# A change to a kernel

A Trainium2 kernel in Tile. Each change is traced through the code before it is run; then its result is given, and at the end why.

## The inputs

From the reference program:

~~~python
kernel_name = 'mk_decoder_preln_d1_seqx_r4_af1ab0'
~~~

The reference program's inputs, by name, type and shape:

~~~text
x: float32 [2, 512, 1024]
ctx_4096: float32 [2, 1024, 1024]
L0_attn_w_qkv: float32 [1536, 1024]
L0_attn_b_qkv: float32 [1536]
L0_attn_w_o: float32 [1024, 1024]
L0_attn_b_o: float32 [1024]
L0_xattn_x1_scale: float32 [1]
L0_xattn_x1_zp: float32 [1]
L0_xattn_x2_scale: float32 [1]
L0_xattn_x2_zp: float32 [1]
L0_ffn_W_org: float32 [1024, 1024]
L0_ffn_lora_down: float32 [8, 1024, 64]
L0_ffn_lora_up: float32 [8, 64, 1024]
L0_ffn_lora_keys: float32 [8, 128]
L0_ffn_Wq: float32 [128, 1024]
~~~

## The kernel

This version passes the check below.

~~~python
import heapq
import math
from contextlib import ExitStack
import concourse.bass as bass
import concourse.tile as tile
from concourse import mybir
from concourse.masks import make_identity
from concourse._compat import with_exitstack
F32 = mybir.dt.float32
BF16 = mybir.dt.bfloat16
AF = mybir.ActivationFunctionType
ALU = mybir.AluOpType
AX = mybir.AxisListType
P = 128
B, S, D = 2, 512, 1024
NH, NKV, HD = 32, 8, 32
CTX = 1024
E, R = 8, 64
KD = 128
NT = S // P
NK = D // P
NC = NH * HD // P
KV = NKV * HD
EPS = 1e-5
QMIN, QMAX = 0.0, 255.0
ROUND = 1.5 * 2.0**23
MASKED = -1e20
BIG = 3.0e38
HALF = 128.0
IN_ORDER = {
    getattr(mybir.EngineType, n) for n in ('PE', 'DVE', 'Activation', 'Pool')
}
RING = 12
SLOT_S = (1.3, 1.9, 2.5, 3.1)
SLOT_T = (2.2, 0.7, 0.5, 0.2)
FILL_1 = 131.0
FILL_2 = 165.0
@with_exitstack
def kernel_body(
    ctx: ExitStack,
    tc: tile.TileContext,
    x: bass.AP,
    cx: bass.AP,
    wqT: bass.AP,
    wkvT: bass.AP,
    bqk: bass.AP,
    bv: bass.AP,
    woT: bass.AP,
    bo: bass.AP,
    qp: bass.AP,
    worgT: bass.AP,
    down: bass.AP,
    up: bass.AP,
    keysT: bass.AP,
    wqfT: bass.AP,
    cos: bass.AP,
    sin: bass.AP,
    out: bass.AP,
):
    nc = tc.nc
    ctx.enter_context(tc.manual_schedule(engines=IN_ORDER))
    stack = ctx.enter_context(ExitStack())
    pool = lambda name, bufs, on=stack, **kw: on.enter_context(tc.tile_pool(name=name, bufs=bufs, **kw))
    PSUM = bass.MemoryType.PSUM
    const = pool("const", 1)
    ring = pool("ring", RING)
    act = pool("act", 3)
    xres = pool("xres", 1)
    xnp = pool("xn", 2)
    small = pool("small", 2)
    ps_mm = pool("ps_mm", 3, space=PSUM)
    attn = ExitStack()
    kvp = pool("kv", 2, attn)
    qtp = pool("qt", 8, attn)
    rope = pool("rope", 2, attn)
    ptp = pool("pt", 1, attn)
    msp = pool("ms", 3, attn)
    ps_sc = pool("ps_sc", 1, attn, space=PSUM)
    ps_pv = pool("ps_pv", 1, attn, space=PSUM)
    def constant(shape, name, dtype=F32):
        return const.tile(shape, dtype, tag=name, name=name)
    def load_x(dst, i):
        nc.sync.dma_start(dst, x[i * P : (i + 1) * P, :])
    xt = [xres.tile([P, D], F32, tag=f"x{t}", name=f"x0_{t}") for t in range(NT)]
    for t in range(NT):
        load_x(xt[t], t)
    bqk_sb = constant([P, NC + 2], "bqk_sb")
    nc.scalar.dma_start(bqk_sb, bqk)
    bv_sb = constant([P, KV], "bv_sb")
    nc.scalar.dma_start(bv_sb, bv.broadcast_to([P, KV]))
    cos_sb = constant([P, S], "cos_sb")
    nc.scalar.dma_start(cos_sb, cos)
    sin_sb = constant([P, S], "sin_sb")
    nc.scalar.dma_start(sin_sb, sin)
    qp_sb = constant([P, 4], "qp_sb")
    nc.scalar.dma_start(qp_sb, qp.broadcast_to([P, 4]))
    keys_sb = constant([P, E], "keys_sb")
    nc.scalar.dma_start(keys_sb, keysT)
    ident = constant([P, P], "ident")
    make_identity(nc, ident)
    identb = constant([P, P], "identb", BF16)
    nc.vector.tensor_copy(identb, ident)
    ones = constant([P, P], "ones")
    nc.gpsimd.memset(ones, 1.0)
    onesb = constant([P, P], "onesb", BF16)
    nc.gpsimd.memset(onesb, 1.0)
    power = constant([P, 1], "power")
    nc.gpsimd.memset(power, -0.5)
    mask = constant([P, S], "mask", BF16)
    nc.gpsimd.memset(mask, 0.0)
    nc.gpsimd.affine_select(
        out=mask[:, S - P :],
        in_=mask[:, S - P :],
        compare_op=ALU.is_ge,
        fill=MASKED,
        base=0,
        pattern=[[-1, P]],
        channel_multiplier=1,
    )
    spread = constant([P, P], "spread", BF16)
    nc.gpsimd.memset(spread, 1.0)
    for sign, base in ((1, -3), (-1, 5)):
        nc.gpsimd.affine_select(
            out=spread,
            in_=spread,
            compare_op=ALU.is_ge,
            fill=0.0,
            base=base,
            pattern=[[-32 * sign, 4], [0, 32]],
            channel_multiplier=sign,
        )
    terms = []
    for i in range(2):
        m = constant([P, NT, 4, 32], f"terms{i}", BF16)
        nc.gpsimd.memset(m, 0.0)
        terms.append(m)
    inv_s = constant([P, 2], "inv_s")
    nc.vector.reciprocal(inv_s[:, 0:1], qp_sb[:, 0:1])
    nc.vector.reciprocal(inv_s[:, 1:2], qp_sb[:, 2:3])
    z_off = constant([P, 2], "z_off")
    for w in range(2):
        nc.vector.tensor_scalar(
            z_off[:, w : w + 1], qp_sb[:, 2 * w + 1 : 2 * w + 2], -1.0, HALF, ALU.mult, ALU.add
        )
    s12 = constant([P, 1], "s12")
    nc.vector.tensor_tensor(s12, qp_sb[:, 0:1], qp_sb[:, 2:3], ALU.mult)
    zs = constant([P, 2], "zs")
    nc.vector.tensor_scalar(zs, z_off, s12, None, ALU.mult)
    zz = constant([P, 1], "zz")
    nc.vector.tensor_scalar(zz, z_off[:, 0:1], zs[:, 1:2], float(CTX), ALU.mult, ALU.mult)
    def load_tiles(src, name, cols, per, width):
        rows = src.shape[0]
        tiles = []
        for j in range(rows // P // per):
            w = ring.tile([P, per, width], F32, tag="w", name=f"{name}{j}")
            nc.sync.dma_start(
                w, src[j * per * P : (j + 1) * per * P, cols].rearrange("(c p) n -> p c n", p=P)
            )
            tiles.append(w)
        return lambda k: tiles[k // per][:, k % per, :]
    def load_rows(src, name):
        n = src.shape[1]
        return load_tiles(src, name, slice(0, n), 1024 // n, n)
    turn = [0]
    def evacuate(dst, src):
        turn[0] += 1
        if turn[0] % 2 and "x1" in done:
            nc.scalar.copy(dst, src)
        else:
            nc.vector.tensor_copy(dst, src)
    def moments(src, name):
        st = small.tile([P, 2, 6], F32, tag="bnst", name=f"st_{name}")
        for h in range(2):
            nc.vector.bn_stats(st[:, h, :], src[:, h * 512 : (h + 1) * 512])
        mv = small.tile([P, 2], F32, tag="mv", name=f"mv_{name}")
        nc.vector.bn_aggr(mv, st.rearrange("p a b -> p (a b)"))
        rstd = small.tile([P, 1], F32, tag="rstd", name=f"rstd_{name}")
        nc.vector.tensor_scalar(rstd, mv[:, 1:2], EPS, None, ALU.add)
        nc.gpsimd.tensor_tensor(rstd, rstd, power, ALU.pow)
        return mv[:, 0:1], rstd
    def normal(dst, src, mean, rstd):
        nc.vector.tensor_scalar(dst, src, mean, rstd, ALU.subtract, ALU.mult)
    def transpose_f32(dst, t, src, name):
        for g in range(NK // 4):
            ps = ps_mm.tile([P, 4, P], F32, tag="mm", name=f"tr_{name}_{g}")
            for j in range(4):
                k = 4 * g + j
                nc.tensor.transpose(ps[:, j, :], src[:, k * P : (k + 1) * P], ident)
                yield 0.11
            evacuate(dst[:, 4 * g : 4 * g + 4, t * P : (t + 1) * P], ps)
    now = [0.0]
    count = [0]
    due = []
    done = set()
    def after(us, fn):
        count[0] += 1
        heapq.heappush(due, (now[0] + us, count[0], fn))
    def tick(us):
        now[0] += us
        while due and due[0][0] <= now[0]:
            heapq.heappop(due)[2]()
    def settle():
        while due:
            heapq.heappop(due)[2]()
    queue = []
    credit = [0.0]
    at = [0]
    def step():
        key, gen = queue[0]
        try:
            us = next(gen)
            credit[0] -= us
            tick(us)
        except StopIteration:
            queue.pop(0)
            if key[0] != "q" and key[0] != "k":
                done.add(key)
    def may_start():
        key = queue[0][0]
        if key == ("post", 0):
            return at[0] > NC
        return key[0] != "q" or key[1] < at[0] + NC - 1
    def fill(us):
        credit[0] += us
        while queue and credit[0] > 0 and may_start():
            step()
    def need(key):
        while key not in done:
            if any(k == key for k, _ in queue):
                step()
            else:
                heapq.heappop(due)[2]()
    side = []
    free = [False]
    def piece(fn, key=None):
        side.append((fn, key))
        if free[0]:
            side_work(1)
    def side_work(n):
        for _ in range(n):
            if side:
                fn, key = side.pop(0)
                fn()
                if key:
                    done.add(key)
    def force(key):
        while key not in done:
            side_work(1)
    swap = [i ^ 1 for i in range(32)]
    xT, kTs, vs, qTs = {}, {}, {}, {}
    def rotate(dst, ps, bias_col, key):
        name = "_".join(map(str, key))
        raw = rope.tile([P, S], F32, tag="raw", name=f"raw_{name}")
        nc.scalar.activation(raw, ps, AF.Identity, bias=bqk_sb[:, bias_col : bias_col + 1])
        def turn_pairs():
            sh = rope.tile([P, S], F32, tag="sh", name=f"sh_{name}", bufs=1)
            nc.vector.stream_shuffle(sh, raw, swap)
            nc.gpsimd.tensor_tensor(raw, raw, cos_sb, ALU.mult)
            nc.vector.tensor_tensor(sh, sh, sin_sb, ALU.mult)
            def add():
                nc.vector.tensor_tensor(dst, raw, sh, ALU.add)
                done.add(key)
            after(2.2, add)
        after(0.9, turn_pairs)
    def g_project(dst, b, w, bias_col, key):
        ps = ps_mm.tile([P, S], F32, tag="mm", name="pj_" + "_".join(map(str, key)))
        for k in range(NK):
            nc.tensor.matmul(ps, w(k), xT[b][:, k, :], start=(k == 0), stop=(k == NK - 1))
            yield 0.86
        rotate(dst, ps, bias_col, key)
    def g_k(b):
        kTs[b] = kvp.tile([P, 2, S], F32, tag="kT", name=f"kT{b}")
        for c in range(2):
            yield from g_project(kTs[b][:, c, :], b, wk[c], NC + c, ("k", b, c))
    def g_q(b, c):
        qTs[b, c] = qtp.tile([P, S], F32, tag="qT", name=f"qT{b}_{c}")
        yield from g_project(qTs[b, c], b, wq[c], c, ("q", b * NC + c))
    def g_v(b, tiles=range(NT)):
        if b not in vs:
            vs[b] = kvp.tile([P, NT, KV], F32, tag="v", name=f"v{b}")
        for t in tiles:
            ps = ps_mm.tile([P, KV], F32, tag="mm", name=f"v_{b}_{t}")
            for k in range(NK):
                nc.tensor.matmul(
                    ps, xT[b][:, k, t * P : (t + 1) * P], wv(k), start=(k == 0), stop=(k == NK - 1)
                )
                yield 0.43
            nc.vector.tensor_tensor(vs[b][:, t, :], ps, bv_sb, ALU.add)
    wvs = load_tiles(wkvT, "wv", slice(KV, 2 * KV), 4, KV)
    wv = wvs
    wk = [load_tiles(wkvT, f"wk{c}_", slice(c * P, (c + 1) * P), NK, P) for c in range(2)]
    wq = [load_tiles(wqT, f"wq{c}_", slice(c * P, (c + 1) * P), NK, P) for c in range(NC)]
    x1_raw = act.tile([P, NT, D], F32, tag="act", name="x1_raw")
    for t in range(NT):
        load_x(x1_raw[:, t, :], NT + t)
    def load_bo(name):
        t = xnp.tile([P, D], F32, tag="xn", name=name)
        nc.scalar.dma_start(t, bo.broadcast_to([P, D]))
        return t
    def run(gen):
        for us in gen:
            tick(us)
    xT[0] = act.tile([P, NK, S], F32, tag="act", name="xT0")
    for t in range(NT):
        xn = xnp.tile([P, D], F32, tag="xn", name=f"xn_a{t}")
        normal(xn, xt[t], *moments(xt[t], f"a{t}"))
        run(transpose_f32(xT[0], t, xn, f"a{t}"))
        run(g_v(0, [t]))
    run(g_k(0))
    bo_sb = load_bo("bo0")
    for t in range(NT):
        mean, rstd = moments(x1_raw[:, t, :], f"a{NT + t}")
        nc.gpsimd.tensor_tensor(xt[t], xt[t], bo_sb, ALU.add)
        normal(x1_raw[:, t, :], x1_raw[:, t, :], mean, rstd)
        if t % 2:
            run(g_q(0, t // 2))
    def g_x1():
        xT[1] = act.tile([P, NK, S], F32, tag="act", name="xT1")
        for t in range(NT):
            yield from transpose_f32(xT[1], t, x1_raw[:, t, :], f"a{NT + t}")
    scale = 1.0 / math.sqrt(HD)
    stats, mT, pts, pvs, oT = {}, {}, {}, {}, {}
    def row(s):
        return slice(32 * s, 32 * s + 32)
    def scores(g, t):
        b, c = divmod(g, NC)
        klen = (t + 1) * P
        if g not in stats:
            stats[g] = small.tile([P, NT, 4, 2], F32, tag="stats", name=f"stats{g}")
        sc = ps_sc.tile([P, 4, S], F32, tag="sc", name=f"sc{g}_{t}")
        for s in range(4):
            nc.tensor.matmul(
                sc[:, s, :klen],
                qTs[b, c][row(s), t * P : (t + 1) * P],
                kTs[b][row(s), c // 4, :klen],
                start=True,
                stop=True,
            )
        tick(0.2 + 0.86 * klen / S)
        for s in range(4):
            ms = msp.tile([P, S], F32, tag="ms", name=f"ms{g}_{t}_{s}")
            least = stats[g][:, t, s, 0:1]
            nc.vector.tensor_tensor_reduce(
                out=ms[:, :klen],
                in0=sc[:, s, :klen],
                in1=mask[:, S - klen :],
                scale=-scale,
                scalar=BIG,
                op0=ALU.add,
                op1=ALU.min,
                accum_out=least,
            )
            nc.scalar.activation(
                ms[:, :klen],
                ms[:, :klen],
                AF.Exp,
                bias=least,
                scale=-1.0,
                accum_out=stats[g][:, t, s, 1:2],
            )
    def split(g):
        st = stats.pop(g)
        nc.vector.reciprocal(st[:, :, :, 1], st[:, :, :, 1])
        nc.gpsimd.tensor_scalar(st[:, :, :, 0], st[:, :, :, 0], 1.0 / scale, None, ALU.mult)
        term = terms[g % 2][:, :, :, 0:6].rearrange("p t s (w i) -> p t s w i", i=3)
        nc.gpsimd.tensor_copy(term[..., 0], st)
        nc.gpsimd.tensor_tensor(st, st, term[..., 0], ALU.subtract)
        nc.gpsimd.tensor_copy(term[..., 1], st)
        nc.gpsimd.tensor_tensor(term[..., 2], st, term[..., 1], ALU.subtract)
    def turn_terms(g):
        ps = ps_mm.tile([P, NT, P], BF16, tag="mm", name=f"tm{g}")
        for t in range(NT):
            nc.tensor.transpose(
                ps[:, t, :], terms[g % 2][:, t, :, :].rearrange("p a b -> p (a b)"), identb
            )
        mT[g] = small.tile([P, S], BF16, tag="mT", name=f"mT{g}")
        nc.scalar.copy(mT[g], ps.rearrange("p a b -> p (a b)"))
        tick(0.3)
    def weights(g, kb):
        b, c = divmod(g, NC)
        n = S - kb * P
        sc = ps_sc.tile([P, 4, S], F32, tag="sc", name=f"st{g}_{kb}")
        for s in range(4):
            nc.tensor.matmul(
                sc[:, s, :n],
                kTs[b][row(s), c // 4, kb * P : (kb + 1) * P],
                qTs[b, c][row(s), kb * P :],
                start=True,
                stop=False,
            )
        for s in range(4):
            nc.tensor.matmul(
                sc[:, s, :n],
                onesb[32 * s : 32 * s + 3, :],
                mT[g][32 * s : 32 * s + 3, kb * P :],
                start=False,
                stop=True,
            )
        tick(0.2 + 1.1 * n / S)
        pt = ptp.tile([P, 4, n], F32, tag=f"pt{kb}", name=f"pt{g}_{kb}")
        nc.scalar.activation(pt, sc[:, :, :n], AF.Exp, scale=scale)
        nc.gpsimd.affine_select(
            out=pt[:, :, :P],
            in_=pt[:, :, :P],
            compare_op=ALU.is_ge,
            fill=0.0,
            base=0,
            pattern=[[0, 4], [1, P]],
            channel_multiplier=-1,
        )
        pts[g, kb] = pt
    def attend(g, kb):
        b, c = divmod(g, NC)
        if kb == 0:
            pvs[g] = ps_pv.tile([P, S], F32, tag="pv", name=f"pv{g}")
        pt = pts.pop((g, kb))
        for s in range(4):
            h = 4 * (c // 4) + s
            nc.tensor.matmul(
                pvs[g][row(s), kb * P :],
                vs[b][:, kb, h * HD : (h + 1) * HD],
                pt[:, s, :],
                start=(kb == 0),
                stop=(kb == NT - 1),
            )
        tick(0.3 + 0.86 * (S - kb * P) / S)
        if kb == NT - 1:
            if c == 0:
                oT[b] = act.tile([P, NC, S], F32, tag="act", name=f"oT{b}")
            inv = ps_mm.tile([P, S], F32, tag="mm", name=f"inv{g}")
            nc.tensor.matmul(inv, spread, mT.pop(g), start=True, stop=True)
            tick(0.3)
            inv_sb = small.tile([P, S], F32, tag="inv", name=f"inv_sb{g}", bufs=1)
            nc.scalar.copy(inv_sb, inv)
            pv = pvs.pop(g)
            after(0.8, lambda: nc.vector.tensor_tensor(oT[b][:, c, :], pv, inv_sb, ALU.mult))
    q1T, x3T, q2, corr, xs, hs = {}, {}, {}, {}, {}, {}
    row_sum = {}
    def load_ctx(b, on, width, dst):
        parts = [(k, c) for k in range(CTX // P) for c in range(0, D, width)]
        raws = {}
        def load(i):
            k, c = parts[i]
            raws[i] = on[0].tile([P, width], F32, tag=on[1], name=f"ctx{b}_{k}_{c}")
            nc.sync.dma_start(raws[i], cx[b][k * P : (k + 1) * P, c : c + width])
        def scaled(i):
            r = raws[i]
            nc.scalar.activation(r, r, AF.Identity, bias=qp_sb[:, 3:4], scale=inv_s[:, 1:2])
        def rounded(i):
            k, c = parts[i]
            if c == 0:
                q2[b, k] = dst(k)
            r = raws.pop(i)
            nc.vector.tensor_scalar(r, r, QMIN, QMAX, ALU.max, ALU.min)
            nc.vector.tensor_scalar(
                q2[b, k][:, c : c + width], r, ROUND, ROUND + HALF, ALU.add, ALU.subtract
            )
        def part(i):
            if i >= 2:
                rounded(i - 2)
            if 1 <= i <= len(parts):
                scaled(i - 1)
            if i < len(parts):
                load(i)
        return [lambda i=i: part(i) for i in range(len(parts) + 2)]
    def g_columns(b):
        corr[b] = const.tile([P, D], F32, tag="corr", name=f"corr{b}")
        for h in range(2):
            cols = slice(h * 512, (h + 1) * 512)
            ps = ps_mm.tile([P, 512], F32, tag="mm", name=f"cs{b}_{h}")
            for k in range(CTX // P):
                nc.tensor.matmul(
                    ps, onesb, q2[b, k][:, cols], start=(k == 0), stop=(k == CTX // P - 1)
                )
                yield 0.22
            nc.scalar.activation(corr[b][:, cols], ps, AF.Identity, scale=zs[:, 0:1])
    def g_tokens(b, t, h, terms_, name, how):
        cols = slice(h * 512, (h + 1) * 512)
        ps = ps_mm.tile([P, 512], F32, tag="mm", name=f"{name}{b}_{t}_{h}")
        for k, (l, r) in enumerate(terms_):
            nc.tensor.matmul(
                ps, l[:, t * P : (t + 1) * P], r[:, cols], start=(k == 0), stop=(k == len(terms_) - 1)
            )
            yield 0.22 if how == "ctx" else 0.86
        xh = xs[b][t][:, cols]
        if how == "ctx":
            nc.vector.scalar_tensor_tensor(xh, ps, s12, xh, ALU.mult, ALU.add)
        else:
            nc.vector.tensor_tensor(xh, xh, ps, ALU.add)
    a1 = {}
    def quantize_rows(b, t):
        name = f"b{b}_{t}"
        xi = xs[b][t]
        got = {}
        def begin():
            got["m"] = moments(xi, name)
        def scaled():
            mean, rstd = got["m"]
            nc.vector.tensor_scalar(rstd, rstd, inv_s[:, 0:1], None, ALU.mult)
            off = small.tile([P, 1], F32, tag="off", name=f"off_{name}")
            nc.vector.scalar_tensor_tensor(off, mean, rstd, qp_sb[:, 1:2], ALU.mult, ALU.subtract)
            got["x"] = xnp.tile([P, D], F32, tag="xn", name=f"xn_{name}")
            nc.vector.tensor_scalar(got["x"], xi, rstd, off, ALU.mult, ALU.subtract)
        def rounded():
            xn = got["x"]
            nc.vector.tensor_scalar(xn, xn, QMIN, QMAX, ALU.max, ALU.min)
            a = small.tile([P, D], BF16, tag="a1", name=f"a1_{name}")
            nc.vector.tensor_scalar(a, xn, ROUND, ROUND + HALF, ALU.add, ALU.subtract)
            a1[b, t] = a
            got["t"] = small.tile([P, 1], F32, tag="total", name=f"total_{name}")
            nc.scalar.activation(xn, a, AF.Copy, accum_out=got["t"])
        def corrected():
            total = got["t"]
            nc.vector.tensor_scalar(total, total, zs[:, 1:2], zz, ALU.mult, ALU.add)
            nc.vector.scalar_tensor_tensor(xi, xi, total, corr[b], ALU.add, ALU.add)
        piece(begin)
        piece(scaled)
        piece(rounded, ("a1", b, t))
        piece(corrected, ("corrected", b, t))
    def g_turn_a(b, t):
        force(("a1", b, t))
        if b not in q1T:
            q1T[b] = act.tile([P, NK, S], BF16, tag="act", name=f"q1T{b}")
        ps = ps_mm.tile([P, NK, P], BF16, tag="mm", name=f"ta{b}_{t}")
        for k in range(NK):
            nc.tensor.transpose(ps[:, k, :], a1[b, t][:, k * P : (k + 1) * P], identb)
            yield 0.06
        evacuate(q1T[b][:, :, t * P : (t + 1) * P], ps)
    x3 = {}
    def norm_rows(b, t):
        got = {}
        def begin():
            got["m"] = moments(xs[b][t], f"c{b}_{t}")
        def end():
            x3[b, t] = xnp.tile([P, D], F32, tag="xn", name=f"xn_c{b}_{t}")
            normal(x3[b, t], xs[b][t], *got["m"])
        piece(begin)
        piece(end, ("x3", b, t))
    xsums = {}
    def g_turn_x(b, t):
        force(("x3", b, t))
        if b not in x3T:
            x3T[b] = act.tile([P, NK, S], F32, tag="act", name=f"x3T{b}")
            xsums[b] = small.tile([P, NT, NK], F32, tag="xsums", name=f"xsums{b}")
        yield from transpose_f32(x3T[b], t, x3.pop((b, t)), f"c{b}_{t}")
        nc.vector.tensor_reduce(
            xsums[b][:, t, :], x3T[b][:, :, t * P : (t + 1) * P], AX.X, ALU.add
        )
    coefs = {}
    NE = E * R // P
    kscale = 1.0 / (S * math.sqrt(KD))
    def g_route(b, wqf):
        xsum = small.tile([P, NK], F32, tag="xsum", name=f"xsum{b}")
        nc.vector.tensor_reduce(xsum, xsums[b].rearrange("p t k -> p k t"), AX.X, ALU.add)
        psq = ps_mm.tile([P, 1], F32, tag="mm", name=f"psq{b}")
        for k in range(NK):
            nc.tensor.matmul(
                psq, wqf(k), xsum[:, k : k + 1], start=(k == 0), stop=(k == NK - 1)
            )
            yield 0.25
        qcol = small.tile([P, 1], F32, tag="qcol", name=f"qcol{b}")
        nc.vector.tensor_copy(qcol, psq)
        qrep = small.tile([P, P], F32, tag="qrep", name=f"qrep{b}", bufs=1)
        nc.vector.tensor_scalar(qrep, ones, qcol, None, ALU.mult)
        coefs[b] = qrep
    def g_route2(b):
        pss = ps_mm.tile([P, E], F32, tag="mm", name=f"pss{b}")
        nc.tensor.matmul(pss, coefs[b], keys_sb, start=True, stop=True)
        yield 0.3
        rmax = small.tile([P, 1], F32, tag="rmax", name=f"rmax{b}")
        nc.vector.tensor_reduce(rmax, pss, AX.X, ALU.max)
        nc.vector.tensor_scalar(rmax, rmax, -kscale, None, ALU.mult)
        ex = small.tile([P, E], F32, tag="ex", name=f"ex{b}")
        rden = small.tile([P, 1], F32, tag="rden", name=f"rden{b}")
        nc.scalar.activation(ex, pss, AF.Exp, bias=rmax, scale=kscale, accum_out=rden)
        nc.vector.reciprocal(rden, rden)
        coef = small.tile([P, NE], F32, tag="coef", name=f"coef{b}")
        pairs = ex.rearrange("p (j e) -> p j e", e=2)
        for e in range(2):
            half = slice(e * R, (e + 1) * R)
            nc.vector.tensor_scalar(
                coef[half, :], pairs[half, :, e], rden[half, :], None, ALU.mult
            )
        coefs[b] = coef
    def g_hidden(b, j, wdown):
        if j % 2 == 0:
            hs[b, j // 2] = ring.tile([P, 2, S], F32, tag="w", name=f"hs{b}_{j // 2}")
        ps = ps_mm.tile([P, S], F32, tag="mm", name=f"h{b}_{j}")
        for k in range(NK):
            nc.tensor.matmul(
                ps,
                wdown(k)[:, j * P : (j + 1) * P],
                x3T[b][:, k, :],
                start=(k == 0),
                stop=(k == NK - 1),
            )
            yield 0.86
        nc.scalar.activation(hs[b, j // 2][:, j % 2, :], ps, AF.Copy, scale=coefs[b][:, j : j + 1])
    def g_post(b, wo, last_loads):
        i0 = b * NT
        w = {}
        def both(t, terms_, name, how=""):
            for h in range(2):
                yield from g_tokens(b, t, h, terms_, name, how)
        def W(t):
            yield from both(t, [(oT[b][:, k, :], wo(k)) for k in range(NC)], "wo")
            quantize_rows(b, t)
        def C(t):
            yield from g_turn_a(b, t)
            force(("corrected", b, t))
            yield from both(t, [(q1T[b][:, k, :], q2[b, k]) for k in range(NK)], "ct", "ctx")
            norm_rows(b, t)
        def X(t):
            yield from g_turn_x(b, t)
        def B_(t):
            yield from both(t, [(x3T[b][:, k, :], w["org"](k)) for k in range(NK)], "wb")
        yield from g_columns(b)
        yield from W(0)
        yield from W(1)
        yield from W(2)
        yield from C(0)
        yield from W(3)
        w["org"] = load_rows(worgT, f"worg{b}_")
        yield from C(1)
        yield from X(0)
        yield from C(2)
        yield from B_(0)
        yield from C(3)
        wqf = load_rows(wqfT, f"wqf{b}_")
        wdown = load_rows(down, f"down{b}_")
        yield from X(1)
        for p in last_loads:
            piece(p)
        yield from B_(1)
        yield from X(2)
        yield from B_(2)
        yield from X(3)
        yield from g_route(b, wqf)
        yield from B_(3)
        yield from g_route2(b)
        wup = load_rows(up, f"up{b}_")
        for j in range(NE):
            yield from g_hidden(b, j, wdown)
        for t in range(NT):
            yield from both(
                t, [(hs[b, j // 2][:, j % 2, :], wup(j)) for j in range(NE)], "up"
            )
            nc.sync.dma_start(out[(i0 + t) * P : (i0 + t + 1) * P, :], xs[b][t])
    def q_work(i):
        return (("q", i), g_q(i // NC, i % NC))
    queue += [q_work(2), ("x1", g_x1()), q_work(3), ("v1", g_v(1)), ("k1", g_k(1))]
    queue += [q_work(i) for i in range(4, B * NC)]
    q2_0, q2_1 = [], []
    def into_0(k):
        if k % 2 == 0:
            q2_0.append(ring.tile([P, 2, D], BF16, tag="w", name=f"q2_0_{k // 2}"))
        return q2_0[k // 2][:, k % 2, :]
    def into_1(k):
        if not q2_1:
            q2_1.append(act.tile([P, CTX // P, D], BF16, tag="act", name="q2_1"))
        return q2_1[0][:, k, :]
    ctx_0 = load_ctx(0, (xnp, "xn"), D, into_0)
    ctx_1 = load_ctx(1, (rope, "raw"), D // 2, into_1)
    last = B * NC
    first = sum(SLOT_S) + NC * (sum(SLOT_S) + sum(SLOT_T)) + SLOT_S[-1]
    second = NC * (sum(SLOT_S) + sum(SLOT_T)) - 2 * SLOT_S[-1]
    rate = FILL_1 / first
    for g in range(last + 1):
        at[0] = g
        if g == NC:
            need(("k", 1, 1))
        for j in range(NT):
            t = NT - 1 - j
            if g < last:
                if j == 0:
                    need(("q", min(g + 1, last - 1)))
                scores(g, t)
            if j == 0 and g:
                if g >= 2:
                    attend(g - 2, NT - 1)
                fill(rate * SLOT_S[t] / 2)
                turn_terms(g - 1)
                if g == NC + 1:
                    rate = FILL_2 / second
                fill(rate * SLOT_S[t] / 2)
            else:
                fill(rate * SLOT_S[t])
            if g:
                weights(g - 1, j)
                side_work(1 + (len(side) > 3))
                if j:
                    attend(g - 1, j - 1)
                fill(rate * SLOT_T[j])
        if g < last:
            split(g)
        if g == 3:
            for p in ctx_0:
                piece(p)
        if g == NC - 1:
            wo_0 = load_rows(woT, "wo0_")
            xs[0] = xt
            queue.append((("post", 0), g_post(0, wo_0, ctx_1)))
    attend(last - 1, NT - 1)
    settle()
    side_work(len(side))
    attn.close()
    free[0] = True
    tail = pool("tail", 13)
    xs[1] = []
    bo_sb = load_bo("bo1")
    for t in range(NT):
        xi = tail.tile([P, D], F32, tag="w", name=f"x1_{t}")
        load_x(xi, NT + t)
        nc.gpsimd.tensor_tensor(xi, xi, bo_sb, ALU.add)
        xs[1].append(xi)
    tiles = []
    for k in range(NC):
        w = tail.tile([P, D], F32, tag="w", name=f"wo1_{k}")
        nc.sync.dma_start(w, woT[k * P : (k + 1) * P, :])
        tiles.append(w)
    queue.append((("post", 1), g_post(1, lambda k: tiles[k], [])))
    need(("post", 1))
_OUTS = [((B * S, D), "float32")]
def _layout(i):
    import numpy as np
    f32 = np.float32
    w, bias = np.asarray(i["L0_attn_w_qkv"]), np.asarray(i["L0_attn_b_qkv"])
    heads = [4 * (4 * (c // 4) + s) + c % 4 for c in range(NC) for s in range(4)]
    perm = np.concatenate([np.arange(h * HD, (h + 1) * HD) for h in heads])
    qd = NH * HD
    inv_freq = 1.0 / np.power(f32(10000.0), np.arange(0, HD, 2, dtype=f32) / f32(HD))
    ang = np.arange(S, dtype=f32)[None, :] * inv_freq.astype(f32)[:, None]
    cos = np.tile(np.repeat(np.cos(ang), 2, axis=0), (P // HD, 1))
    sign = np.tile(np.array([-1.0, 1.0], f32), P // 2)[:, None]
    sin = np.tile(np.repeat(np.sin(ang), 2, axis=0), (P // HD, 1)) * sign
    qk_bias = np.concatenate([bias[:qd][perm], bias[qd : qd + KV]])
    given = {
        "x": np.asarray(i["x"]).reshape(B * S, D),
        "ctx": np.asarray(i["ctx_4096"]),
        "wqT": w[:qd][perm].T,
        "wkvT": w[qd:].T,
        "bqk": qk_bias.reshape(NC + 2, P).T,
        "bv": bias[qd + KV :].reshape(1, KV),
        "woT": np.asarray(i["L0_attn_w_o"]).T[perm],
        "bo": np.asarray(i["L0_attn_b_o"]).reshape(1, D),
        "qp": np.concatenate(
            [np.asarray(i[f"L0_xattn_{n}"]).reshape(1) for n in ("x1_scale", "x1_zp", "x2_scale", "x2_zp")]
        ).reshape(1, 4),
        "worgT": np.asarray(i["L0_ffn_W_org"]).T,
        "down": np.asarray(i["L0_ffn_lora_down"]).transpose(1, 0, 2).reshape(D, E * R),
        "up": np.asarray(i["L0_ffn_lora_up"]).reshape(E * R, D),
        "keysT": np.asarray(i["L0_ffn_lora_keys"]).T,
        "wqfT": np.asarray(i["L0_ffn_Wq"]).T,
        "cos": cos.astype(f32),
        "sin": sin.astype(f32),
    }
    return {f"in_{n}_dram": np.ascontiguousarray(a) for n, a in given.items()}
def kernel(**inputs):
    import numpy as _np
    import concourse.bacc as _bacc
    import concourse.tile as _tile
    from concourse import mybir as _mybir
    from concourse.bass_utils import run_bass_kernel_spmd as _run
    nc = _bacc.Bacc("TRN2", target_bir_lowering=False, num_devices=1)
    arrays = _layout(inputs)
    args = []
    for name, a in arrays.items():
        args.append(nc.dram_tensor(name, a.shape, _mybir.dt.from_np(a.dtype), kind="ExternalInput").ap())
    for i, (shape, dtype) in enumerate(_OUTS):
        dt = _mybir.dt.from_np(_np.dtype(dtype))
        args.append(nc.dram_tensor(f"out_{i}_dram", shape, dt, kind="ExternalOutput").ap())
    with _tile.TileContext(nc) as tc:
        kernel_body(tc, *args)
    r = _run(nc, [arrays], core_ids=[0])
    return r.results[0]["out_0_dram"].reshape(B, S, D)
~~~

## The check

Each version is built for the chip and then run in the instruction-level simulator with its race detector on. The run must end, and the outputs must be finite and agree with the reference within bounds. A version can fail by a data race, a semaphore race, a deadlock, NaN or inf, wrong values, a read of memory that it has not written, or a refusal by the build. The simulator fills memory that was never written with NaN and refuses most reads of bytes that still belong to an earlier tile. Tile gives a tile its slot at its first write; tiles of one tag take their slots in the order in which the code first writes them, while other ready work may be reordered; a deadlock over slots is found when the kernel is built. The race detector takes semaphore waits and drains, with what follows from them, as order. Queue order serves between TensorE's matmuls and transposes, except in the row-tile case below; on another engine it does not order a compute instruction's write after an earlier compute instruction's read, whatever the distance. It also counts as data races, when nothing orders them, two engines on one PSUM bank and 32-partition quadrant, reads included; two matmuls from different row tiles of one tiling mode into one bank and quadrant; and two Pool instructions in which different Q7 cores both read or both write the same 16 partitions, the cores being counted from each operand's start partition. A wait on an engine's compute instruction covers its earlier compute instructions. Most reads of SBUF or PSUM bytes last written under another tensor's name are refused, padding included.

## Change 1, to the kernel above

~~~diff
--- before.py
+++ after.py
@@ -1,4 +1,3 @@
-import heapq
 import math
 from contextlib import ExitStack
 import concourse.bass as bass
@@ -31,8 +30,9 @@
     getattr(mybir.EngineType, n) for n in ('PE', 'DVE', 'Activation', 'Pool')
 }
 RING = 12
-SLOT_S = (1.3, 1.9, 2.5, 3.1)
-SLOT_T = (2.2, 0.7, 0.5, 0.2)
+SLOT_S = (1.8, 2.3, 2.9, 3.4)
+SLOT_T = (2.2, 0.6, 0.4, 0.1)
+SIDE = (3.4, 2.6, 1.9, 1.7)
 FILL_1 = 131.0
 FILL_2 = 165.0
 @with_exitstack
@@ -82,20 +82,7 @@
     def load_x(dst, i):
         nc.sync.dma_start(dst, x[i * P : (i + 1) * P, :])
     xt = [xres.tile([P, D], F32, tag=f"x{t}", name=f"x0_{t}") for t in range(NT)]
-    for t in range(NT):
-        load_x(xt[t], t)
-    bqk_sb = constant([P, NC + 2], "bqk_sb")
-    nc.scalar.dma_start(bqk_sb, bqk)
-    bv_sb = constant([P, KV], "bv_sb")
-    nc.scalar.dma_start(bv_sb, bv.broadcast_to([P, KV]))
-    cos_sb = constant([P, S], "cos_sb")
-    nc.scalar.dma_start(cos_sb, cos)
-    sin_sb = constant([P, S], "sin_sb")
-    nc.scalar.dma_start(sin_sb, sin)
-    qp_sb = constant([P, 4], "qp_sb")
-    nc.scalar.dma_start(qp_sb, qp.broadcast_to([P, 4]))
-    keys_sb = constant([P, E], "keys_sb")
-    nc.scalar.dma_start(keys_sb, keysT)
+    load_x(xt[0], 0)
     ident = constant([P, P], "ident")
     make_identity(nc, ident)
     identb = constant([P, P], "identb", BF16)
@@ -134,20 +121,6 @@
         m = constant([P, NT, 4, 32], f"terms{i}", BF16)
         nc.gpsimd.memset(m, 0.0)
         terms.append(m)
-    inv_s = constant([P, 2], "inv_s")
-    nc.vector.reciprocal(inv_s[:, 0:1], qp_sb[:, 0:1])
-    nc.vector.reciprocal(inv_s[:, 1:2], qp_sb[:, 2:3])
-    z_off = constant([P, 2], "z_off")
-    for w in range(2):
-        nc.vector.tensor_scalar(
-            z_off[:, w : w + 1], qp_sb[:, 2 * w + 1 : 2 * w + 2], -1.0, HALF, ALU.mult, ALU.add
-        )
-    s12 = constant([P, 1], "s12")
-    nc.vector.tensor_tensor(s12, qp_sb[:, 0:1], qp_sb[:, 2:3], ALU.mult)
-    zs = constant([P, 2], "zs")
-    nc.vector.tensor_scalar(zs, z_off, s12, None, ALU.mult)
-    zz = constant([P, 1], "zz")
-    nc.vector.tensor_scalar(zz, z_off[:, 0:1], zs[:, 1:2], float(CTX), ALU.mult, ALU.mult)
     def load_tiles(src, name, cols, per, width):
         rows = src.shape[0]
         tiles = []
@@ -162,9 +135,10 @@
         n = src.shape[1]
         return load_tiles(src, name, slice(0, n), 1024 // n, n)
     turn = [0]
+    xn_done = []
     def evacuate(dst, src):
         turn[0] += 1
-        if turn[0] % 2 and "x1" in done:
+        if turn[0] % 2 or not xn_done:
             nc.scalar.copy(dst, src)
         else:
             nc.vector.tensor_copy(dst, src)
@@ -188,20 +162,7 @@
                 nc.tensor.transpose(ps[:, j, :], src[:, k * P : (k + 1) * P], ident)
                 yield 0.11
             evacuate(dst[:, 4 * g : 4 * g + 4, t * P : (t + 1) * P], ps)
-    now = [0.0]
-    count = [0]
-    due = []
     done = set()
-    def after(us, fn):
-        count[0] += 1
-        heapq.heappush(due, (now[0] + us, count[0], fn))
-    def tick(us):
-        now[0] += us
-        while due and due[0][0] <= now[0]:
-            heapq.heappop(due)[2]()
-    def settle():
-        while due:
-            heapq.heappop(due)[2]()
     queue = []
     credit = [0.0]
     at = [0]
@@ -210,7 +171,6 @@
         try:
             us = next(gen)
             credit[0] -= us
-            tick(us)
         except StopIteration:
             queue.pop(0)
             if key[0] != "q" and key[0] != "k":
@@ -229,39 +189,42 @@
             if any(k == key for k, _ in queue):
                 step()
             else:
-                heapq.heappop(due)[2]()
-    side = []
+                side_piece()
+    soon, side = [], []
+    spare = [0.0]
     free = [False]
-    def piece(fn, key=None):
-        side.append((fn, key))
+    def piece(us, fn, key=None, where=side):
+        where.append((us, fn, key))
         if free[0]:
-            side_work(1)
-    def side_work(n):
-        for _ in range(n):
-            if side:
-                fn, key = side.pop(0)
-                fn()
-                if key:
-                    done.add(key)
+            side_work(100.0)
+    def side_piece():
+        us, fn, key = (soon or side).pop(0)
+        fn()
+        spare[0] -= us
+        if key:
+            done.add(key)
+    def side_work(us):
+        spare[0] = min(spare[0], 1.0) + us
+        while (soon or side) and spare[0] > 0:
+            side_piece()
     def force(key):
         while key not in done:
-            side_work(1)
+            side_piece()
     swap = [i ^ 1 for i in range(32)]
     xT, kTs, vs, qTs = {}, {}, {}, {}
     def rotate(dst, ps, bias_col, key):
         name = "_".join(map(str, key))
-        raw = rope.tile([P, S], F32, tag="raw", name=f"raw_{name}")
-        nc.scalar.activation(raw, ps, AF.Identity, bias=bqk_sb[:, bias_col : bias_col + 1])
-        def turn_pairs():
+        bias = bqk_sb[:, bias_col : bias_col + 1]
+        bias_swapped = bsw_sb[:, bias_col : bias_col + 1]
+        def first():
             sh = rope.tile([P, S], F32, tag="sh", name=f"sh_{name}", bufs=1)
-            nc.vector.stream_shuffle(sh, raw, swap)
-            nc.gpsimd.tensor_tensor(raw, raw, cos_sb, ALU.mult)
-            nc.vector.tensor_tensor(sh, sh, sin_sb, ALU.mult)
-            def add():
-                nc.vector.tensor_tensor(dst, raw, sh, ALU.add)
-                done.add(key)
-            after(2.2, add)
-        after(0.9, turn_pairs)
+            nc.vector.stream_shuffle(sh, ps, swap)
+            nc.vector.scalar_tensor_tensor(sh, sh, bias_swapped, sin_sb, ALU.add, ALU.mult)
+            def second():
+                nc.vector.scalar_tensor_tensor(dst, ps, bias, cos_sb, ALU.add, ALU.mult)
+                nc.vector.tensor_tensor(dst, dst, sh, ALU.add)
+            soon.insert(0, (1.5, second, key))
+        piece(1.5, first, None, soon)
     def g_project(dst, b, w, bias_col, key):
         ps = ps_mm.tile([P, S], F32, tag="mm", name="pj_" + "_".join(map(str, key)))
         for k in range(NK):
@@ -286,40 +249,84 @@
                 )
                 yield 0.43
             nc.vector.tensor_tensor(vs[b][:, t, :], ps, bv_sb, ALU.add)
-    wvs = load_tiles(wkvT, "wv", slice(KV, 2 * KV), 4, KV)
-    wv = wvs
+    wv = load_tiles(wkvT, "wv", slice(KV, 2 * KV), 4, KV)
+    for t in range(1, NT):
+        load_x(xt[t], t)
+    bv_sb = constant([P, KV], "bv_sb")
+    nc.sync.dma_start(bv_sb, bv.broadcast_to([P, KV]))
     wk = [load_tiles(wkvT, f"wk{c}_", slice(c * P, (c + 1) * P), NK, P) for c in range(2)]
-    wq = [load_tiles(wqT, f"wq{c}_", slice(c * P, (c + 1) * P), NK, P) for c in range(NC)]
+    bqk_sb = constant([P, NC + 2], "bqk_sb")
+    nc.sync.dma_start(bqk_sb, bqk)
+    cos_sb = constant([P, S], "cos_sb")
+    nc.sync.dma_start(cos_sb, cos)
+    sin_sb = constant([P, S], "sin_sb")
+    nc.sync.dma_start(sin_sb, sin)
+    wq = [load_tiles(wqT, f"wq{c}_", slice(c * P, (c + 1) * P), NK, P) for c in range(2)]
     x1_raw = act.tile([P, NT, D], F32, tag="act", name="x1_raw")
     for t in range(NT):
         load_x(x1_raw[:, t, :], NT + t)
+    wq += [load_tiles(wqT, f"wq{c}_", slice(c * P, (c + 1) * P), NK, P) for c in range(2, NC)]
+    qp_sb = constant([P, 4], "qp_sb")
+    nc.sync.dma_start(qp_sb, qp.broadcast_to([P, 4]))
+    keys_sb = constant([P, E], "keys_sb")
+    nc.sync.dma_start(keys_sb, keysT)
     def load_bo(name):
         t = xnp.tile([P, D], F32, tag="xn", name=name)
         nc.scalar.dma_start(t, bo.broadcast_to([P, D]))
         return t
     def run(gen):
-        for us in gen:
-            tick(us)
+        for _ in gen:
+            pass
     xT[0] = act.tile([P, NK, S], F32, tag="act", name="xT0")
+    xn0 = []
+    def norm_x0(t):
+        xn0.append(xnp.tile([P, D], F32, tag="xn", name=f"xn_a{t}"))
+        normal(xn0[t], xt[t], *moments(xt[t], f"a{t}"))
+    norm_x0(0)
+    norm_x0(1)
     for t in range(NT):
-        xn = xnp.tile([P, D], F32, tag="xn", name=f"xn_a{t}")
-        normal(xn, xt[t], *moments(xt[t], f"a{t}"))
-        run(transpose_f32(xT[0], t, xn, f"a{t}"))
+        run(transpose_f32(xT[0], t, xn0[t], f"a{t}"))
+        if t + 2 < NT:
+            norm_x0(t + 2)
         run(g_v(0, [t]))
-    run(g_k(0))
+    xn_done.append(True)
+    bsw_sb = constant([P, NC + 2], "bsw_sb")
+    nc.vector.stream_shuffle(bsw_sb, bqk_sb, swap)
     bo_sb = load_bo("bo0")
-    for t in range(NT):
+    def norm_x1(t):
         mean, rstd = moments(x1_raw[:, t, :], f"a{NT + t}")
-        nc.gpsimd.tensor_tensor(xt[t], xt[t], bo_sb, ALU.add)
         normal(x1_raw[:, t, :], x1_raw[:, t, :], mean, rstd)
-        if t % 2:
-            run(g_q(0, t // 2))
+    for c in range(2):
+        kTs[0] = kTs[0] if c else kvp.tile([P, 2, S], F32, tag="kT", name="kT0")
+        run(g_project(kTs[0][:, c, :], 0, wk[c], NC + c, ("k", 0, c)))
+        side_work(10.0)
+        norm_x1(c)
+        nc.gpsimd.tensor_tensor(xt[c], xt[c], bo_sb, ALU.add)
+    for c in range(2):
+        run(g_q(0, c))
+        side_work(10.0)
+        norm_x1(2 + c)
+        nc.gpsimd.tensor_tensor(xt[2 + c], xt[2 + c], bo_sb, ALU.add)
+    inv_s = constant([P, 2], "inv_s")
+    nc.vector.reciprocal(inv_s[:, 0:1], qp_sb[:, 0:1])
+    nc.vector.reciprocal(inv_s[:, 1:2], qp_sb[:, 2:3])
+    z_off = constant([P, 2], "z_off")
+    for w in range(2):
+        nc.vector.tensor_scalar(
+            z_off[:, w : w + 1], qp_sb[:, 2 * w + 1 : 2 * w + 2], -1.0, HALF, ALU.mult, ALU.add
+        )
+    s12 = constant([P, 1], "s12")
+    nc.vector.tensor_tensor(s12, qp_sb[:, 0:1], qp_sb[:, 2:3], ALU.mult)
+    zs = constant([P, 2], "zs")
+    nc.vector.tensor_scalar(zs, z_off, s12, None, ALU.mult)
+    zz = constant([P, 1], "zz")
+    nc.vector.tensor_scalar(zz, z_off[:, 0:1], zs[:, 1:2], float(CTX), ALU.mult, ALU.mult)
     def g_x1():
         xT[1] = act.tile([P, NK, S], F32, tag="act", name="xT1")
         for t in range(NT):
             yield from transpose_f32(xT[1], t, x1_raw[:, t, :], f"a{NT + t}")
     scale = 1.0 / math.sqrt(HD)
-    stats, mT, pts, pvs, oT = {}, {}, {}, {}, {}
+    stats, mT, invs, pts, pvs, oT = {}, {}, {}, {}, {}, {}
     def row(s):
         return slice(32 * s, 32 * s + 32)
     def scores(g, t):
@@ -336,7 +343,6 @@
                 start=True,
                 stop=True,
             )
-        tick(0.2 + 0.86 * klen / S)
         for s in range(4):
             ms = msp.tile([P, S], F32, tag="ms", name=f"ms{g}_{t}_{s}")
             least = stats[g][:, t, s, 0:1]
@@ -375,7 +381,13 @@
             )
         mT[g] = small.tile([P, S], BF16, tag="mT", name=f"mT{g}")
         nc.scalar.copy(mT[g], ps.rearrange("p a b -> p (a b)"))
-        tick(0.3)
+    def spread_sums(g):
+        invs[g] = ps_mm.tile([P, S], F32, tag="mm", name=f"inv{g}")
+        nc.tensor.matmul(invs[g], spread, mT[g], start=True, stop=True)
+    def keep_sums(g):
+        inv_sb = small.tile([P, S], F32, tag="inv", name=f"inv_sb{g}", bufs=1)
+        nc.scalar.copy(inv_sb, invs[g])
+        invs[g] = inv_sb
     def weights(g, kb):
         b, c = divmod(g, NC)
         n = S - kb * P
@@ -396,7 +408,6 @@
                 start=False,
                 stop=True,
             )
-        tick(0.2 + 1.1 * n / S)
         pt = ptp.tile([P, 4, n], F32, tag=f"pt{kb}", name=f"pt{g}_{kb}")
         nc.scalar.activation(pt, sc[:, :, :n], AF.Exp, scale=scale)
         nc.gpsimd.affine_select(
@@ -423,17 +434,10 @@
                 start=(kb == 0),
                 stop=(kb == NT - 1),
             )
-        tick(0.3 + 0.86 * (S - kb * P) / S)
         if kb == NT - 1:
             if c == 0:
                 oT[b] = act.tile([P, NC, S], F32, tag="act", name=f"oT{b}")
-            inv = ps_mm.tile([P, S], F32, tag="mm", name=f"inv{g}")
-            nc.tensor.matmul(inv, spread, mT.pop(g), start=True, stop=True)
-            tick(0.3)
-            inv_sb = small.tile([P, S], F32, tag="inv", name=f"inv_sb{g}", bufs=1)
-            nc.scalar.copy(inv_sb, inv)
-            pv = pvs.pop(g)
-            after(0.8, lambda: nc.vector.tensor_tensor(oT[b][:, c, :], pv, inv_sb, ALU.mult))
+            nc.vector.tensor_tensor(oT[b][:, c, :], pvs.pop(g), invs.pop(g), ALU.mult)
     q1T, x3T, q2, corr, xs, hs = {}, {}, {}, {}, {}, {}
     row_sum = {}
     def load_ctx(b, on, width, dst):
@@ -455,14 +459,16 @@
             nc.vector.tensor_scalar(
                 q2[b, k][:, c : c + width], r, ROUND, ROUND + HALF, ALU.add, ALU.subtract
             )
-        def part(i):
-            if i >= 2:
-                rounded(i - 2)
-            if 1 <= i <= len(parts):
-                scaled(i - 1)
-            if i < len(parts):
-                load(i)
-        return [lambda i=i: part(i) for i in range(len(parts) + 2)]
+        n = len(parts)
+        load(0)
+        load(1)
+        for i in range(n):
+            piece(0.8, lambda i=i: scaled(i))
+            def turn_over(i=i):
+                rounded(i)
+                if i + 2 < n:
+                    load(i + 2)
+            piece(1.4 * width / D + 0.2, turn_over)
     def g_columns(b):
         corr[b] = const.tile([P, D], F32, tag="corr", name=f"corr{b}")
         for h in range(2):
@@ -513,10 +519,10 @@
             total = got["t"]
             nc.vector.tensor_scalar(total, total, zs[:, 1:2], zz, ALU.mult, ALU.add)
             nc.vector.scalar_tensor_tensor(xi, xi, total, corr[b], ALU.add, ALU.add)
-        piece(begin)
-        piece(scaled)
-        piece(rounded, ("a1", b, t))
-        piece(corrected, ("corrected", b, t))
+        piece(1.9, begin)
+        piece(1.5, scaled)
+        piece(1.5, rounded, ("a1", b, t))
+        piece(1.6, corrected, ("corrected", b, t))
     def g_turn_a(b, t):
         force(("a1", b, t))
         if b not in q1T:
@@ -534,8 +540,8 @@
         def end():
             x3[b, t] = xnp.tile([P, D], F32, tag="xn", name=f"xn_c{b}_{t}")
             normal(x3[b, t], xs[b][t], *got["m"])
-        piece(begin)
-        piece(end, ("x3", b, t))
+        piece(1.9, begin)
+        piece(1.0, end, ("x3", b, t))
     xsums = {}
     def g_turn_x(b, t):
         force(("x3", b, t))
@@ -560,7 +566,7 @@
             yield 0.25
         qcol = small.tile([P, 1], F32, tag="qcol", name=f"qcol{b}")
         nc.vector.tensor_copy(qcol, psq)
-        qrep = small.tile([P, P], F32, tag="qrep", name=f"qrep{b}", bufs=1)
+        qrep = small.tile([P, P], F32, tag="a1", name=f"qrep{b}")
         nc.vector.tensor_scalar(qrep, ones, qcol, None, ALU.mult)
         coefs[b] = qrep
     def g_route2(b):
@@ -596,55 +602,63 @@
             )
             yield 0.86
         nc.scalar.activation(hs[b, j // 2][:, j % 2, :], ps, AF.Copy, scale=coefs[b][:, j : j + 1])
-    def g_post(b, wo, last_loads):
+    def g_post(b, wo, more):
         i0 = b * NT
         w = {}
-        def both(t, terms_, name, how=""):
+        def half(t, h, terms_, name, how=""):
+            yield from g_tokens(b, t, h, terms_, name, how)
+        def W(t, h):
+            yield from half(t, h, [(oT[b][:, k, :], wo(k)) for k in range(NC)], "wo")
+            if h:
+                quantize_rows(b, t)
+        def A(t):
+            yield from g_turn_a(b, t)
+        def C(t):
+            force(("corrected", b, t))
             for h in range(2):
-                yield from g_tokens(b, t, h, terms_, name, how)
-        def W(t):
-            yield from both(t, [(oT[b][:, k, :], wo(k)) for k in range(NC)], "wo")
-            quantize_rows(b, t)
-        def C(t):
-            yield from g_turn_a(b, t)
-            force(("corrected", b, t))
-            yield from both(t, [(q1T[b][:, k, :], q2[b, k]) for k in range(NK)], "ct", "ctx")
+                yield from half(t, h, [(q1T[b][:, k, :], q2[b, k]) for k in range(NK)], "ct", "ctx")
             norm_rows(b, t)
         def X(t):
             yield from g_turn_x(b, t)
-        def B_(t):
-            yield from both(t, [(x3T[b][:, k, :], w["org"](k)) for k in range(NK)], "wb")
+        def B_(t, h):
+            yield from half(t, h, [(x3T[b][:, k, :], w["org"](k)) for k in range(NK)], "wb")
         yield from g_columns(b)
-        yield from W(0)
-        yield from W(1)
-        yield from W(2)
-        yield from C(0)
-        yield from W(3)
-        w["org"] = load_rows(worgT, f"worg{b}_")
-        yield from C(1)
-        yield from X(0)
-        yield from C(2)
-        yield from B_(0)
-        yield from C(3)
+        yield from W(0, 0)
+        yield from W(0, 1)
+        for t in range(1, NT):
+            yield from W(t, 0)
+            yield from A(t - 1)
+            if t == NT - 1:
+                yield from X(0)
+            yield from W(t, 1)
+            if t == NT - 1:
+                w["org"] = load_rows(worgT, f"worg{b}_")
+            yield from C(t - 1)
+        yield from B_(0, 0)
+        yield from A(NT - 1)
+        yield from X(1)
+        yield from B_(0, 1)
+        yield from C(NT - 1)
         wqf = load_rows(wqfT, f"wqf{b}_")
         wdown = load_rows(down, f"down{b}_")
-        yield from X(1)
-        for p in last_loads:
-            piece(p)
-        yield from B_(1)
+        if more:
+            more()
+        yield from B_(1, 0)
         yield from X(2)
-        yield from B_(2)
+        yield from B_(1, 1)
+        yield from B_(2, 0)
+        yield from B_(2, 1)
         yield from X(3)
+        yield from B_(3, 0)
         yield from g_route(b, wqf)
-        yield from B_(3)
+        yield from B_(3, 1)
         yield from g_route2(b)
         wup = load_rows(up, f"up{b}_")
         for j in range(NE):
             yield from g_hidden(b, j, wdown)
         for t in range(NT):
-            yield from both(
-                t, [(hs[b, j // 2][:, j % 2, :], wup(j)) for j in range(NE)], "up"
-            )
+            for h in range(2):
+                yield from half(t, h, [(hs[b, j // 2][:, j % 2, :], wup(j)) for j in range(NE)], "up")
             nc.sync.dma_start(out[(i0 + t) * P : (i0 + t + 1) * P, :], xs[b][t])
     def q_work(i):
         return (("q", i), g_q(i // NC, i % NC))
@@ -659,8 +673,6 @@
         if not q2_1:
             q2_1.append(act.tile([P, CTX // P, D], BF16, tag="act", name="q2_1"))
         return q2_1[0][:, k, :]
-    ctx_0 = load_ctx(0, (xnp, "xn"), D, into_0)
-    ctx_1 = load_ctx(1, (rope, "raw"), D // 2, into_1)
     last = B * NC
     first = sum(SLOT_S) + NC * (sum(SLOT_S) + sum(SLOT_T)) + SLOT_S[-1]
     second = NC * (sum(SLOT_S) + sum(SLOT_T)) - 2 * SLOT_S[-1]
@@ -683,26 +695,29 @@
                 if g == NC + 1:
                     rate = FILL_2 / second
                 fill(rate * SLOT_S[t] / 2)
+                spread_sums(g - 1)
             else:
                 fill(rate * SLOT_S[t])
             if g:
                 weights(g - 1, j)
-                side_work(1 + (len(side) > 3))
+                if not j:
+                    keep_sums(g - 1)
+            side_work(SIDE[j])
+            if g:
                 if j:
                     attend(g - 1, j - 1)
                 fill(rate * SLOT_T[j])
         if g < last:
             split(g)
         if g == 3:
-            for p in ctx_0:
-                piece(p)
+            load_ctx(0, (xnp, "xn"), D, into_0)
         if g == NC - 1:
             wo_0 = load_rows(woT, "wo0_")
             xs[0] = xt
-            queue.append((("post", 0), g_post(0, wo_0, ctx_1)))
+            queue.append((("post", 0), g_post(0, wo_0, lambda: load_ctx(1, (rope, "raw"), D // 2, into_1))))
     attend(last - 1, NT - 1)
-    settle()
-    side_work(len(side))
+    while soon or side:
+        side_piece()
     attn.close()
     free[0] = True
     tail = pool("tail", 13)
@@ -718,7 +733,7 @@
         w = tail.tile([P, D], F32, tag="w", name=f"wo1_{k}")
         nc.sync.dma_start(w, woT[k * P : (k + 1) * P, :])
         tiles.append(w)
-    queue.append((("post", 1), g_post(1, lambda k: tiles[k], [])))
+    queue.append((("post", 1), g_post(1, lambda k: tiles[k], None)))
     need(("post", 1))
 _OUTS = [((B * S, D), "float32")]
 def _layout(i):
~~~

### Trace

Step 1. The diff in order.
- `heapq` goes, the SLOT values change and `SIDE` is added. This moves emission points only.
- The constant loads move to `nc.sync`, after the `wv` loads. The `inv_s`..`zz` arithmetic moves after the prologue.
- `evacuate` alternates ACT and DVE once `xn_done` is set (tag "mm").
- `after/tick/settle` are replaced by `soon`, `side` and `spare`.
- `rotate` reads `ps` in PSUM directly, twice, from side pieces, using the new `bsw_sb`. Tag "raw" is left to ctx_1.
- The prologue is reordered: `norm_x0`, `norm_x1`, direct `g_project` calls.
- `spread_sums/keep_sums` split the inverse out of `attend` (tags "mm", "inv").
- `load_ctx` pushes pieces itself. `qrep` moves to tag "a1".
- `g_post` is reordered: A split from C, halves interleaved, X(0) moved before W(3,1).
- The main loop calls `side_work(SIDE[j])`.

Step 2. Are the new names written before they are read? `bqk_sb`, `cos_sb` and `sin_sb` are loaded before the first projection. `bsw_sb` gets its `stream_shuffle` before `run(g_project(...))`, which is the first caller of `rotate`. `qp_sb` is loaded ahead of the `reciprocal`s. `g_v` needs `bv_sb`, loaded after `wv`. These are closed by emission order and tracked dependencies.

Step 3. Are the new operands legal? `scalar_tensor_tensor(dst, ps, bias, cos_sb, ...)` has one PSUM tensor and one SBUF tensor, and the Trainium skill's PSUM page allows VectorE one tensor input from PSUM. `attend` multiplies `pvs` (PSUM) by `invs.pop(g)`, which `keep_sums` at j=0 has replaced by SBUF `inv_sb`. `stream_shuffle` reads `ps`, fp32, into SBUF; the Trainium skill does not say more about that source.

Step 4. Can held `ps_mm` tiles exceed 3? `first` = 10.4 + 8·13.7 + 3.4 = 123.4, so the rate is 1.062. The fill is 11.0 in g=0 and 14.5 per later group. At the start of g=3 the total is 40.1. Work up to k1 c0 is 37.9, to c1 44.8, to q4 51.7, so `need(("q", 4))` steps through k1 c1 and q4 with no side piece between them. k1 c0 was rotated at g=2, j=3 (spare 2.7 against 3.0). Two tiles are held. At g=9, j=0, q15 pends, a column sum is open and `tm` is third: exactly 3. No overflow.

Step 5. Is `q2[0, 7]` present when `g_columns(0)` reads it at g=9? The ctx pieces cost 8·2.4 = 19.2. Spare after the forced q5 rotation is about -0.3, and g=4..8 supply 48.0. Rotations q6..q14 take 27, leaving about 20.7. It is present, narrowly.

Step 6. Tags "a1" and "xn". A(t) precedes the push of quantize t+1, so at most two `a1` tiles live. For "xn", x3_0 and x3_1 are held together, and Q3's tile is pushed only after X(0). `qrep` comes after A(3). Two slots suffice.

Step 7. Tag "act", `pool("act", 3)`. First writes in order: x1_raw, xT0, xT1, oT0 (g=2), then the rest. `oT[1]` is first written by `attend(8, 3)` at g=10, j=0. q15 was emitted at g=9, so a slot is free then. When does post 0 reach its tiles? The rate from g=9 is 165/102.8 = 1.605. Post starts with about 1.9 of credit, and its cumulative fill is about 21 at the start of g=10, 43 at g=11 and 65 at g=12.
Post work: columns 3.5, W(0) to 17.3, W(1,0) 24.2, A(0) 24.7, W(1,1) 31.5, C(0) 35.1, W(2,0) 41.9, A(1), W(2,1) 49.3, C(1) 52.8, W(3,0) 59.7, A(2) 60.2, X(0) 61.1, W(3,1) 68.
So `q1T0` is written at 24.7, after oT1. The three slots hold oT0, oT1 and q1T0.

Step 8. What does X(0) need? `x3T[b] = act.tile(...)` gets its slot at the first `evacuate` in `transpose_f32`. oT1 lives until post 1. q1T0 is read by C(2) and C(3), emitted later. oT0 is read by W(3,1), `(oT[b][:, k, :], wo(k))`, also emitted later: `yield from X(0)` stands before `yield from W(t, 1)`. Before the change W(3) was wholly emitted ahead of X(0). The evacuation therefore waits for W(3,1) on PE.

Step 9. Can PE reach the end of W(3,1) by itself? ps_mm has room: two `tr` tiles plus one `wo`. But W(3,1) costs 6.9 and the fills are short. X(0) falls in g=11, j=2: the fill goes from 57.8 to 61.5. One x3T evacuation is on ACT and one on DVE, since `turn` alternates, and both need the slot.
Next PE runs `weights(10, 2)`. Its sc slot is freed by reductions emitted before the evacuations. Its `nc.scalar.activation(pt, ...)` sits behind the blocked evacuation in ACT's fixed order. `attend(10, 1)` passes and the fill reaches 62.1. Then `scores(11, 0)` needs the single `ps_sc` slot, still held by the tile that activation must read. PE stops there with W(3,1) at 62 of 68.

Step 10. The cycle: ACT evacuation → slot of oT0 → W(3,1) on PE → `scores(11, 0)` ahead of it → ps_sc slot → ACT exp behind the evacuation. `manual_schedule(engines=IN_ORDER)` keeps PE, ACT and DVE in written order, so nothing can step round it. Would a shift of a few microseconds escape? The longest single S fill is 5.46, below 6.9, and j=0's longer window has `turn_terms`, whose ACT copy `weights` needs. The cycle does not hang on exact estimates.

Step 11. Weighing. Steps 2 to 6 show no earlier fault, the thinnest being the ctx margin of step 5. The act slot cycle is certain on every schedule and would be met while the kernel is built, before any race or value could appear. The forecast is a deadlock over the "act" slots at X(0) of batch 0.

Verdict before the run: it deadlocks (chance of passing: 6 in 100).

### Result

The version deadlocked.

~~~text
DeadlockException: Deadlock detected!
Tile ctx1_1_0_3231 (needed by I-3232, InstDMACopy from kernel.py::449) is waiting for a slot of tag 'raw' of pool 'rope' (bufs=2); all of that tag's slots are held by ctx1_0_0_3138, ctx1_0_512_3140.
Tile x3T0_2727 (needed by I-2734, InstTensorCopy from kernel.py::144) is waiting for a slot of tag 'act' of pool 'act' (bufs=3); all of that tag's slots are held by oT0_768, oT1_2334, q1T0_2347.
Tile sc11_0_2763 (needed by I-2764, InstMatmult from kernel.py::339) is waiting for a slot of tag 'sc' of pool 'ps_sc' (bufs=1); all of that tag's slots are held by st10_2_2744.
Tile worg0_2_2851 (needed by I-2852, InstDMACopy from kernel.py::129) is waiting for a slot of tag 'w' of pool 'ring' (bufs=12); all of that tag's slots are held by q2_0_0_1176, q2_0_1_1224, q2_0_2_1601, q2_0_3_1840, wo0_2_1894, wo0_3_1896, wo0_4_1898, wo0_5_1900, wo0_6_1902, wo0_7_1904, worg0_0_2847, worg0_1_2849.
If the tiles on a line above must be live at the same time, raise bufs= for their tag or give some of them another tag.
  line 787, in kernel: with _tile.TileContext(nc) as tc:
~~~

## Trying a fix

Steps 8 to 10 found it: x3T0_2727 waits for an "act" slot held by oT0_768, oT1_2334 and q1T0_2347, while sc11_0_2763 waits for st10_2_2744. X(0) must follow the matmuls of W(3,1), yet precede that row's "xn" pieces, as step 6 relies on.

~~~diff
--- before.py
+++ after.py
@@ -611,4 +611,6 @@
             yield from half(t, h, [(oT[b][:, k, :], wo(k)) for k in range(NC)], "wo")
             if h:
+                if t == NT - 1:
+                    yield from X(0)
                 quantize_rows(b, t)
         def A(t):
@@ -629,6 +631,4 @@
             yield from W(t, 0)
             yield from A(t - 1)
-            if t == NT - 1:
-                yield from X(0)
             yield from W(t, 1)
             if t == NT - 1:
~~~

The last read of oT[b] now precedes the first write of x3T[b], in both batches. The quantize pieces of row 3 are pushed only after X(0) has released x3_0, so two "xn" slots still suffice even if a fill stops inside X(0). Two "mm" slots serve X(0), with at most tm and inv beside its open tile. A fault later in the build or a race that the deadlock hid remains the main risk. Chance of passing: 83 in 100.

The patched version passed the check.

The run confirms the order: no deadlock over slots is left, and no race or wrong value shows in the simulator; the patched version was not run on a chip. The patch cures the fault. It gives up only the early place of X(0), between the two halves of W(3), and keeps the other interleaving. The two hunks were tested together, so the run does not prove that the delayed `quantize_rows` was needed. The code shows no other place to mend.

## Why change 1 failed

The rule comes from the code (`bufs`, `IN_ORDER`) and the message: the release of a slot must not itself wait, through the order of the in-order engines, for the instruction that waits for that slot. What protected these lines before the change was the order of `g_post`: the original kernel emitted all of W(3) before X(0), so the last matmuls that read `oT[b]` never stood behind a wait for its slot.

On a chip. The build stops while the instructions are being ordered, so no program exists and nothing reaches a chip.

The trace in hindsight. Steps 7 to 10 decided it; the result bears out the order that they derive.

Step 10's bound, "longest single S fill is 5.46", is of the wrong window, so it does not prove that "the cycle does not hang on exact estimates". If X(0) fell early in the j = 0 T fill, PE could run on to the next `weights`: (2.2 + 2.9) × 1.605 = 8.19, above 0.88 + 6.88 = 7.76, so a narrow escape exists. It lies about 10 of fill from where the trace puts X(0), so a shift of a few microseconds would not reach it.

Step 3 is false in its last clause, on the source of `stream_shuffle`: the Trainium skill's PSUM page lets VectorE read any dtype from PSUM, which covers the fp32 `ps`.

The passing run of the patched version settles step 5, that `q2[0, 7]` is present when the column sums read it, and the "mm" count of step 4 held as well.

To carry over. When a piece that first writes a tile of a full tag is moved earlier, check that the last reader of the tile it must displace is still emitted before it, or can still run while it waits, counting the in-order work that other interleaved pieces place between them.
